# A change to a kernel

A Trainium2 kernel in Tile for eight cores. Each change is traced through the code before it is run; then its result is given, and at the end why.

## The inputs

From the reference program:

~~~python
kernel_name = 'mk_adj_resnorm_d4_adj_r2_817e0f'
~~~

The reference program's inputs, by name, type and shape, before any split over the cores:

~~~text
x: bfloat16 [2048, 256]
adj: bfloat16 [2048, 2048]
L0_gnn_W: bfloat16 [4, 64, 64]
L0_gnn_V: bfloat16 [4, 2, 64, 1]
L0_gnn_enc_bn_gamma: bfloat16 [256]
L0_gnn_enc_bn_beta: bfloat16 [256]
L0_gnn_enc_mlp_W: bfloat16 [256, 256]
L0_gnn_enc_mlp_b: bfloat16 [256]
L0_gnn_enc_mlp_bn_gamma: bfloat16 [256]
L0_gnn_enc_mlp_bn_beta: bfloat16 [256]
L0_gnn_dec_mlp_W: bfloat16 [256, 256]
L0_gnn_dec_mlp_b: bfloat16 [256]
L0_gnn_dec_mlp_bn_gamma: bfloat16 [256]
L0_gnn_dec_mlp_bn_beta: bfloat16 [256]
L1_gnn_W: bfloat16 [256, 256]
L2_gnn_Wq: bfloat16 [256, 256]
L2_gnn_bq: bfloat16 [256]
L2_gnn_Wk: bfloat16 [256, 256]
L2_gnn_bk: bfloat16 [256]
L2_gnn_Wv: bfloat16 [256, 256]
L2_gnn_bv: bfloat16 [256]
L3_gnn_W: bfloat16 [256, 256]
L3_gnn_b: bfloat16 [256]
~~~

## The kernel

This version passes the check below. Parts that the changes do not touch are left out, as marked.

~~~python
import concourse.bass as bass
from concourse import mybir
from concourse.kernels.custom_comms.operand import get_peer_info
from concourse.libnrt import ArmIdentity
from concourse.masks import make_identity
CORES = ("core_a", "core_b", "hbm")
AF = mybir.ActivationFunctionType
OP = mybir.AluOpType
AX = mybir.AxisListType
BF = mybir.dt.bfloat16
F32 = mybir.dt.float32
I32 = mybir.dt.int32
ET = mybir.EngineType
EPS_BN = 1e-6
EPS_LN = 1e-5
EPS_DEG = 1e-8
def input_shard_spec():
    return {"x": (CORES, None), "adj": (CORES, None)}
def kernel(tc, ins, outs):
    nc = tc.nc
    groups = [list(range(8))]
    out = outs[0]
    with tc.sbuf_pool(name="sb", bufs=1) as sb:
        def tile(shape, dt, name, tag=None, bufs=1):
            return sb.tile(shape, dt, name=name, tag=tag or name, bufs=bufs)
        recv = {}
        half = ([128, 8, 256], BF)
        for name, (shape, dt) in dict(
            f2=([128, 8, 256], BF), xw=([128, 8, 2, 4, 66], BF), st1=([128, 8, 12], F32),
            st2=([128, 8, 12], F32), h0=half, h1=half, st3=([128, 8, 12], F32), x10=half, x11=half,
            x2t0=half, x2t1=half, v=([128, 8, 2, 256], BF), x30=half, x31=half, o0=half, o1=half,
        ).items():
            recv[name] = tile(shape, dt, "g_" + name)
        names = list(recv)
        with tc.collective(replica_groups=groups, shared_outs=[t[120:128] if n == "f2" else t[:] for n, t in recv.items()], sems=len(names)) as cc:
            def gather(name, src, pattern="R p f -> S p R f", dst=None):
                sem = cc.sems[names.index(name)]
                dst = recv[name][:] if dst is None else dst
                inc = cc.remote_dma_broadcast_einops(dst, src, remote_sem=sem, repeat=pattern)
                cc.wait_inc(sem, inc, acquire=[dst])
                return recv[name]
            def collect(srcs, dst):
                by_place = {(a.logical, a.pa.rid): a.pa for a in (ArmIdentity(k, n=128) for k in range(128))}
                for arm in tc.SwitchCoreId([ET.Pool, ET.SP], n=128):
                    rank = arm.logical % 8
                    chip = [by_place[arm.logical - rank + r, arm.pa.rid] for r in range(8)]
                    routes = [get_peer_info(pa, chip[0]) for pa in chip]
                    if rank:
                        for name, src in srcs:
                            cc.remote_dma(recv[name][:, rank, :], src, remote_sem=cc.sems[names.index(name)], pid=routes[rank].peer_pid,
                                          routing_id=routes[rank].peer_routing_id, dma_engine_mask=routes[rank].peer_dma_mask)
                    else:
                        for c, (name, src) in enumerate(srcs):
                            nc.sync.dma_start(out=dst[:, c, 0], in_=src)
                        for c, (name, src) in enumerate(srcs):
                            got = recv[name][:, 1:8, :]
                            cc.wait_inc(cc.sems[names.index(name)], sum(bin(p.peer_dma_mask).count("1") for p in routes[1:]), acquire=[got])
                            nc.sync.dma_start(out=dst[:, c, 1:8], in_=got)
            with tc.manual_schedule(engines={ET.PE, ET.DVE, ET.Activation}):
                body(tc, nc, sb, tile, ins, out, gather, recv, collect)
def body(tc, nc, sb, tile, ins, out, gather, recv, collect):
    V, S, PE, G = nc.vector, nc.scalar, nc.tensor, nc.gpsimd
    def ts(out, in0, s1, op0, s2=None, op1=None):
        if op1 is None:
            V.tensor_scalar(out=out, in0=in0, scalar1=s1, scalar2=None, op0=op0)
        else:
            V.tensor_scalar(out=out, in0=in0, scalar1=s1, scalar2=s2, op0=op0, op1=op1)
    def tt(out, a, b, op, eng=None):
        (eng or V).tensor_tensor(out=out, in0=a, in1=b, op=op)
    def stt(out, a, s, b, op0, op1):
        V.scalar_tensor_tensor(out=out, in0=a, scalar=s, in1=b, op0=op0, op1=op1)
    wl = tile([128, 2, 64], BF, "wl")
    nc.scalar.dma_start(out=wl[:], in_=ins["L0_gnn_W"][:, :, :].rearrange("(c h) d e -> (h d) c e", h=2))
    vb = tile([128, 2, 2, 64], BF, "vb")
    for hh, eng in enumerate((nc.sync, nc.scalar)):
        eng.dma_start(out=vb[hh * 64:(hh + 1) * 64].rearrange("p c k e -> p c (k e)"),
                      in_=ins["L0_gnn_V"][:, :, :, :].rearrange("(c t) k d o -> t c (k d o)", t=2)[hh:hh + 1].to_broadcast([64, 2, 128]))
    x = tile([128, 2, 256], BF, "x")
    nc.sync.dma_start(out=x[:], in_=ins["x"][:, :].rearrange("(c p) f -> p c f", p=128))
    adj = tile([128, 2, 2048], BF, "adj")
    for q in range(2):
        nc.sync.dma_start(out=adj[:, :, q * 1024:(q + 1) * 1024], in_=ins["adj"][:, q * 1024:(q + 1) * 1024].rearrange("(c p) j -> p c j", p=128))
    wnames = ["L0_gnn_enc_mlp_W", "L0_gnn_dec_mlp_W", "L1_gnn_W", "L2_gnn_Wq", "L2_gnn_Wk", "L2_gnn_Wv", "L3_gnn_W"]
    vec_names = ["L0_gnn_enc_bn_gamma", "L0_gnn_enc_bn_beta", "L0_gnn_enc_mlp_b", "L0_gnn_enc_mlp_bn_gamma",
                 "L0_gnn_enc_mlp_bn_beta", "L0_gnn_dec_mlp_b", "L0_gnn_dec_mlp_bn_gamma", "L0_gnn_dec_mlp_bn_beta",
                 "L2_gnn_bq"]
    nv = len(vec_names)
    wall = tile([128, len(wnames), 2, 256], BF, "wall")
    wload = {n: wall[:, k] for k, n in enumerate(wnames)}
    vecs = tile([16, 256], BF, "vecs")
    rows = tile([1, 2, 256], BF, "rows")
# ... lines 92 to 96 left out
    S.activation(warm[:], ones[:, 0:2], AF.Sigmoid)
    ident = tile([128, 128], BF, "ident")
    make_identity(nc, ident[:])
    f2g = recv["f2"]
    G.memset(f2g[0:96], 0.0)
    G.memset(f2g[96:120], 0.0)
    bd = tile([128, 2, 128], BF, "bd")
    V.memset(bd[:], 0.0)
    xwo = tile([128, 2, 4, 66], BF, "xwo")
    V.memset(xwo[:, :, :, 64:66], 1.0)
    identf = tile([128, 8], F32, "identf")
    V.tensor_copy(identf[:], ident[:, 120:128])
    onecol = tile([128, 1], F32, "onecol")
    V.tensor_reduce(out=onecol[:], in_=identf[:, 4:8], axis=AX.X, op=OP.add)
    ident2 = tile([128, 128], BF, "ident2")
    ts(ident2[:], ident[:], 2.0, OP.mult)
    with tc.psum_pool(name="psA", bufs=1) as ps:
        def ptile(shape, dt, tag, bufs):
            return ps.tile(shape, dt, name=tag, tag=tag, bufs=bufs)
        def small(shape, dt):
            return ptile(shape, dt, "small", 2)
        def preheat(n):
            hz = small([128, 512], F32)
            for k in range(n):
                PE.matmul(hz[:], lhsT=ones[:], rhs=ones[:].unsqueeze(1).to_broadcast([128, 4, 128]), start=True, stop=True)
        preheat(6)
        px = small([128, 2, 2, 128], BF)
        for fc in range(2):
            for c in range(2):
                PE.transpose(px[:, fc, c, :], x[:, c, fc * 128:(fc + 1) * 128], ident[:])
        xt = tile([128, 2, 256], BF, "xt")
        S.copy(xt[:], px[:].rearrange("p a b c -> p a (b c)"))
        preheat(2)
        wvm = tile([128, 2, 2, 64], F32, "wvm")
        wvr = tile([128, 2, 2], F32, "wvr")
        tt(wvm[:], vb[:], wl[:].unsqueeze(2).to_broadcast([128, 2, 2, 64]), OP.mult)
        V.tensor_reduce(out=wvr[:], in_=wvm[:], axis=AX.X, op=OP.add)
        wvf = wv[:].rearrange("p a k b -> p (a k b)")
# ... lines 135 to 138 left out
        for hh in range(2):
            rws = slice(hh * 64, (hh + 1) * 64)
            o = (1 + hh) * 128 + 124 + hh
            V.tensor_copy(wvf[rws, o:o + 387:386], wvr[rws, :, 0])
        p = small([128, 256], F32)
        for c in range(2):
            PE.matmul(p[:], lhsT=wv[:, c, 0, :], rhs=xt[:, c, :], start=(c == 0), stop=(c == 1))
        f2 = tile([128, 256], BF, "f2")
        ts(f2[:], p[:], onecol[:, 0:1], OP.add)
        gather("f2", f2[120:128], dst=f2g[120:128])
        f1 = tile([128, 4, 256], BF, "f1", "f1")
        for c in range(2):
            p = small([128, 2, 256], F32)
            for hh in range(2):
                PE.matmul(p[:, hh, :], lhsT=wv[:, c, 1 + hh, :], rhs=xt[:, c, :], start=True, stop=True)
            if c == 0:
                tt(f1[:, 0:2, :], p[:], identf[:, 0:2].unsqueeze(2).to_broadcast([128, 2, 256]), OP.add)
            else:
                for hh in range(2):
                    S.activation(f1[:, 2 + hh, :], p[:, hh, :], AF.Identity, bias=identf[:, 2 + hh:3 + hh])
        for hh in range(2):
            rws = slice(hh * 64, (hh + 1) * 64)
            V.tensor_copy(bd[rws, :, hh * 64:(hh + 1) * 64], wl[rws, :, :])
        p = small([128, 2, 2, 128], F32)
        for c in range(2):
            for fc in range(2):
                PE.matmul(p[:, c, fc, :], lhsT=xt[:, fc, c * 128:(c + 1) * 128], rhs=bd[:, fc, :], start=True, stop=True)
        S.copy(xwo[:, :, :, 0:64], p[:].rearrange("p c f (h d) -> p c (f h) d", d=64))
        xwg = gather("xw", xwo[:], pattern="R p c h d -> S p R c h d")
        V.memset(wall[:, :, 0, 0:1], 0.0)
        for n in wnames[:2]:
            nc.sync.dma_start(out=wload[n], in_=ins[n][:, :].rearrange("(c p) f -> p c f", p=128))
        for k, n in enumerate(vec_names):
            nc.sync.dma_start(out=vecs[k:k + 1, :], in_=ins[n][:].unsqueeze(0))
        for n in wnames[2:]:
            nc.sync.dma_start(out=wload[n], in_=ins[n][:, :].rearrange("(c p) f -> p c f", p=128))
        for k, n in enumerate(("L2_gnn_bv", "L3_gnn_b")):
            nc.sync.dma_start(out=rows[:, k, :], in_=ins[n][:].unsqueeze(0))
        adjt = tile([128, 16, 256], BF, "adjt")
        def adj_transpose(q, c, copy):
            p = small([128, 4, 128], BF)
            for k in range(4):
                jc = 4 * q + k
                PE.transpose(p[:, k, :], adj[:, c, jc * 128:(jc + 1) * 128], ident[:])
            copy(adjt[:, 4 * q:4 * q + 4, c * 128:(c + 1) * 128], p[:])
        et = [tile([128, 16, 256], BF, "et%d" % h) for h in range(4)]
        nm01 = tile([128, 16, 256], BF, "nm01")
# ... lines 186 to 189 left out
        def z_group(g):
            h, q = divmod(g, 4)
            z = ptile([128, 4, 256], F32, "z", 2)
            for k in range(4):
                jc = 4 * q + k
                PE.matmul(z[:, k, :], lhsT=f2g[:, jc // 2, (jc % 2) * 128:(jc % 2 + 1) * 128], rhs=f1[:, h, :], start=True, stop=True)
            S.activation(et[h][:, 4 * q:4 * q + 4, :], z[:], AF.Sigmoid)
        def prod(h, q, eng=None):
            sl = slice(4 * q, 4 * q + 4)
            tt(et[h][:, sl, :], et[h][:, sl, :], adjt[:, sl, :], OP.mult, eng)
        def tree(h, n, eng=None):
            if n == 8:
                mx = mxs[h] = tile([128, 8, 256], BF, "mx%d" % h, "mx", 2)
                tt(mx[:], et[h][:, 0:8, :], et[h][:, 8:16, :], OP.max, eng)
            else:
                mx = mxs[h]
                tt(mx[:, 0:n, :], mx[:, 0:n, :], mx[:, n:2 * n, :], OP.max, eng)
        pmx = {}
        def max_transpose(h):
            p = pmx[h] = small([128, 2, 128], BF)
            for c in range(2):
                PE.transpose(p[:, c, :], mxs[h][:, 0, c * 128:(c + 1) * 128], ident[:])
        def max_diag(h):
            nm = tile([128, 2], F32, "nm%d" % h)
            V.tensor_reduce(out=nm[:], in_=pmx[h][:], axis=AX.X, op=OP.max, negate=True)
            for c in range(2):
                ts(dg[h][:, c, :], ident[:], nm[:, c:c + 1], OP.mult, 0.0, OP.min)
            ts(nmax[:, h, :], nm[:], 0.0, OP.min)
        mbs = {}
        def max_bcast_mm(h):
            mbs[h] = small([128, 256], F32)
            PE.matmul(mbs[h][:], lhsT=ones[:], rhs=dg[h][:].rearrange("p c i -> p (c i)"), start=True, stop=True)
        def max_bcast_copy(h):
            mb = tile([128, 256], BF, "mb%d" % h)
            V.tensor_copy(mb[:], mbs[h][:])
            mbs[h] = mb
        def sub(h, q):
            sl = slice(4 * q, 4 * q + 4)
            tt(et[h][:, sl, :], et[h][:, sl, :], mbs[h][:].unsqueeze(1).to_broadcast([128, 4, 256]), OP.add)
        def exp_sb(h, q):
            S.activation(et[h][:, 8 * q:8 * q + 8, :], et[h][:, 8 * q:8 * q + 8, :], AF.Exp)
        def exp_ps(h, q):
            db = dg[h][:].rearrange("p c i -> p (c i)").unsqueeze(1).to_broadcast([128, 2, 256])
            z = ptile([128, 4, 256], F32, "z", 2)
            for k in range(2):
                jc = 4 * q + 2 * k
                PE.matmul(z[:, 2 * k:2 * k + 2, :], lhsT=ident[:], rhs=et[h][:, jc:jc + 2, :], start=True, stop=False)
                PE.matmul(z[:, 2 * k:2 * k + 2, :], lhsT=ones[:], rhs=db, start=False, stop=True)
            S.activation(et[h][:, 4 * q:4 * q + 4, :], z[:], AF.Exp)
        acc, nmx = [], []
        def nonedge(c, qs):
            if 0 in qs:
                nmx.append(ptile([128, 4, 66], F32, "acc", 2))
            for jc in qs:
                PE.matmul(nmx[c][:], lhsT=nm01[:, jc, c * 128:(c + 1) * 128],
                          rhs=xwg[:, jc // 2, jc % 2, :, :].rearrange("p h d -> p (h d)"), start=(jc == 0), stop=(jc == 15))
        def att(h, qs=range(4)):
            for q in qs:
                for c in range(2):
                    if len(acc) <= c:
                        acc.append(ptile([128, 4, 66], F32, "acc", 2))
                    for jc in range(4 * q, 4 * q + 4):
                        PE.matmul(acc[c][:, h, 0:65], lhsT=et[h][:, jc, c * 128:(c + 1) * 128],
                                  rhs=xwg[:, jc // 2, jc % 2, h, 0:65], start=(jc == 0), stop=(jc == 15))
        nmxs = tile([128, 2, 4, 66], F32, "nmxs")
        araw = tile([128, 2, 4, 66], F32, "araw")
        def correct(h):
            for c in range(2):
                stt(araw[:, c, h, 0:65], nmxs[:, c, h, 0:65], wrow[:, h, c:c + 1], acc[c][:, h, 0:65], OP.mult, OP.subtract)
# ... lines 259 to 261 left out
        def finish(h0, h1):
            ts(r[:, :, h0:h1], araw[:, :, h0:h1, 64], -0.5, OP.min)
            V.reciprocal(r[:, :, h0:h1], r[:, :, h0:h1])
            for c in range(2):
                tt(xa[:, c, h0:h1], araw[:, c, h0:h1, 0:64], r[:, c, h0:h1].unsqueeze(2).to_broadcast([128, h1 - h0, 64]), OP.mult)
        def edge_only(h, q, eng=None):
            sl = slice(4 * q, 4 * q + 4)
            tt(et[h][:, sl, :], et[h][:, sl, :], nm01[:, sl, :], OP.mult, eng)
# ... lines 270 to 360 left out
        dd = tile([128, 4], F32, "dd")
# ... lines 362 to 378 left out
    with tc.psum_pool(name="psB", bufs=1, reuse_waits="tile") as ps:
        def small(shape, dt):
            return ps.tile(shape, dt, name="small", tag="small", bufs=4)
        def big(shape, dt):
            return ps.tile(shape, dt, name="big", tag="big", bufs=2)
        def wtile(shape, dt):
            return ps.tile(shape, dt, name="wt", tag="wt", bufs=1)
        hp = ps.tile([128, 512], F32, name="heat", tag="heat", bufs=1)
        def heat(n, gate=None):
            if gate is not None:
                PE.matmul(hp[0:1, 0:8], lhsT=gate.bitcast(BF)[:, 1:2], rhs=adj[:, 0, 0:8], start=True, stop=True)
            for k in range(n):
                PE.matmul(hp[:], lhsT=ident[:], rhs=adj[:, k % 2, 0:512], start=True, stop=True)
        def transposed(n):
            wt = tile([128, 2, 256], BF, "t_" + n)
            p = big([128, 2, 2, 128], BF)
            for a in range(2):
                for b in range(2):
                    PE.transpose(p[:, b, a, :], wload[n][:, a, b * 128:(b + 1) * 128], ident[:])
            S.copy(wt[:], p[:].rearrange("p a b c -> p a (b c)"))
            return wt
        def to_cols(src):
            res = []
            for fc in range(2):
                p = small([128, 2, 128], BF)
                for c in range(2):
                    PE.transpose(p[:, c, :], src[:, c, fc * 128:(fc + 1) * 128], ident[:])
                res.append(p[:].rearrange("p a b -> p (a b)"))
            return res
        def rsqrt_steps(out, var, eps, fold, name):
            n = out.shape[1]
            t = tile([128, 6, n], F32, name + "_rs")
            v, y, f, u, q = (t[:, k, :] for k in range(5))
            return [
                lambda: ts(v, var, eps, OP.add) if isinstance(eps, float) else tt(v, var, eps, OP.add),
                lambda: ts(y.bitcast(I32), v.bitcast(I32), -0.5, OP.mult, float(0x5F1FFFF9), OP.add),
                lambda: tt(u, y, y, OP.mult),
                lambda: ts(f, y, -0.6941095198745708, OP.mult) if fold is None else stt(f, y, -0.6941095198745708, fold, OP.mult, OP.mult),
                lambda: tt(u, u, v, OP.mult),
                lambda: stt(q, u, -3.346113, u, OP.add, OP.mult),
                lambda: stt(q, q, 4.440480, u, OP.add, OP.mult),
                lambda: stt(out, q, -3.533617, f, OP.add, OP.mult),
            ]
        def rsqrt(out, var, eps, fold, name):
            for step in rsqrt_steps(out, var, eps, fold, name):
                step()
# ... lines 425 to 429 left out
        def vec(n):
            return vt[:, :, vec_names.index(n)]
        def bn_send(tag, srcs):
            st = tile([128, 2, 6], F32, "st_" + tag)
            for c in range(2):
                V.bn_stats(st[:, c, :], srcs[c])
            return gather(tag, st[:].rearrange("p a b -> p (a b)"))
        def bn_coef(tag, g, gamma, beta):
            mv = tile([128, 2, 2], F32, "mv_" + tag)
            sc = tile([128, 2], F32, "s_" + tag)
            nmean = tile([128, 2], F32, "nmean_" + tag)
            gv = g[:].rearrange("p r (c k) -> p c r k", c=2)
            for c in range(2):
                V.bn_aggr(mv[:, c, :], gv[:, c])
            if tag == "st3":
                heat(5, mv[:, 1, 1:2])
            steps = rsqrt_steps(sc[:], mv[:, :, 1], EPS_BN, vec(gamma), "bn_" + tag)
            for step in steps[:2]:
                step()
            ts(nmean[:], mv[:, :, 0], -1.0, OP.mult)
            for step in steps[2:]:
                step()
            t = tile([128, 2], F32, "t_" + tag)
            for c in range(2):
                stt(t[:, c:c + 1], nmean[:, c:c + 1], sc[:, c:c + 1], vec(beta)[:, c:c + 1], OP.mult, OP.add)
            return [sc[:, c:c + 1] for c in range(2)], [t[:, c:c + 1] for c in range(2)]
        def affine(dst, src, s, t):
            ts(dst[:, 0, :], src[0], s[0], OP.mult, t[0], OP.add)
            S.activation(dst[:, 1, :], src[1], AF.Identity, bias=t[1], scale=s[1])
        def linear_t(w, src, add=None):
            res = []
            for ec in range(2):
                p = small([128, 256], F32)
                if add is not None:
                    PE.matmul(p[:], lhsT=ident[:], rhs=add[:, ec, :], start=True, stop=False)
                for k in range(2):
                    PE.matmul(p[:], lhsT=w[:, k, ec * 128:(ec + 1) * 128], rhs=src[:, k, :], start=(add is None and k == 0), stop=(k == 1))
                res.append(p)
            return res
        def elu(dst, u, full, b, name):
            m = tile([128, 2, 256], F32, name + "_m", "elu_m", 1)
            e = tile([128, 2, 256], F32, name + "_e", "elu_e", 1)
            d = tile([128, 2, 256], F32, name + "_d", "elu_d", 1)
            if b is None:
                ts(m[:, 0], u[0][:], 0.0, OP.min)
                S.activation(m[:, 1], u[1][:], AF.Relu, scale=-1.0)
                bm = [-1.0, -1.0]
            else:
                ts(m[:, 0], u[0][:], b[0][:, 0:1], OP.add, 0.0, OP.min)
                S.activation(m[:, 1], u[1][:], AF.Relu, bias=b[2][:, 1:2], scale=-1.0)
                bm = [b[1][:, c:c + 1] for c in range(2)]
            heat(4)
            S.activation(e[:, 0], m[:, 0], AF.Exp)
            S.activation(e[:, 1], m[:, 1], AF.Exp, scale=-1.0)
            stt(d[:, 0], full[0][:], bm[0], m[:, 0], OP.add, OP.subtract)
            stt(d[:, 1], full[1][:], bm[1], m[:, 1], OP.add, OP.add)
            for c in range(2):
                tt(dst[:, c], d[:, c], e[:, c], OP.add)
        def bias_cols(n):
            t = tile([128, 2, 2], F32, "b_" + n)
            ts(t[:, 0, :], vec(n), -1.0, OP.add)
            ts(t[:, 1, :], vec(n), -1.0, OP.mult)
            return vec(n), t[:, 0, :], t[:, 1, :]
        xct = to_cols(xa[:].rearrange("p c h d -> p c (h d)"))
        g1 = bn_send("st1", xct)
        wenct = transposed("L0_gnn_enc_mlp_W")
        heat(1)
        p = wtile([128, 2, 128], BF)
        for c in range(2):
            PE.transpose(p[:, c, :], bd[:, c, :], ident[:])
        bdt = tile([128, 2, 128], BF, "bdt")
        S.copy(bdt[:], p[:])
        ts(flag[:], araw[:, :, 0, 64], -0.5, OP.is_lt)
        rp = tile([128, 2, 4], F32, "rp")
        stt(rp[:], r[:], -1.0, flag[:].unsqueeze(2).to_broadcast([128, 2, 4]), OP.mult, OP.mult)
        dfl = tile([128, 2, 128], BF, "dfl")
        for c in range(2):
            ts(dfl[:, c, :], ident[:], flag[:, c:c + 1], OP.mult)
        pf = wtile([128, 256], F32)
        PE.matmul(pf[:], lhsT=ones[:], rhs=dfl[:].rearrange("p c i -> p (c i)"), start=True, stop=True)
        wdect = transposed("L0_gnn_dec_mlp_W")
        heat(1)
        wqt = transposed("L2_gnn_Wq")
        heat(1)
        wkt = transposed("L2_gnn_Wk")
        heat(6)
        ddi = tile([128, 4], F32, "ddi")
        steps = rsqrt_steps(ddi[:], dd[:], 0.0, None, "deg")
        for k in range(8):
            steps[k]()
            if k == 1:
                edge_only(1, 0)
        s1, t1 = bn_coef("st1", g1, "L0_gnn_enc_bn_gamma", "L0_gnn_enc_bn_beta")
        xnt = tile([128, 2, 256], BF, "xnt")
        affine(xnt, xct, s1, t1)
        benc = bias_cols("L0_gnn_enc_mlp_b")
        bdec = bias_cols("L0_gnn_dec_mlp_b")
# ... lines 527 to 533 left out
        hg = []
        for c in range(2):
            p = small([128, 2, 128], BF)
            for fc in range(2):
                PE.transpose(p[:, fc, :], ht[:, fc, c * 128:(c + 1) * 128], ident[:])
            (V.tensor_copy if c else S.copy)(hr[:, c, :], p[:].rearrange("p a b -> p (a b)"))
            hg.append(gather("h%d" % c, hr[:, c, :]))
            if c == 0:
                g2 = bn_send("st2", [ht[:, c, :] for c in range(2)])
        edge_only(1, 3)
        for q in range(4):
            edge_only(3, q)
        w3t = transposed("L3_gnn_W")
        heat(6)
        s2, t2 = bn_coef("st2", g2, "L0_gnn_enc_mlp_bn_gamma", "L0_gnn_enc_mlp_bn_beta")
        t2f = tile([128, 2, 256], F32, "t2f", "f1")
        for c in range(2):
            ts(t2f[:, c, :], pf[:], t2[c], OP.mult)
        di = [ddi[:, k:k + 1] for k in range(4)]
        dsq = tile([128, 4], F32, "dsq")
        tt(dsq[:], dd[:], ddi[:], OP.mult)
        edd = tile([128, 4], F32, "edd")
        ts(edd[:], dd[:], EPS_LN, OP.mult)
        yr = tile([128, 2, 4, 64], BF, "yr")
        ac = [big([128, 4, 64], F32) for c in range(2)]
        for cj in range(2):
            for c in range(2):
                for h in range(4):
                    for rk in range(8):
                        PE.matmul(ac[c][:, h, :], lhsT=et[h][:, 2 * rk + cj, c * 128:(c + 1) * 128],
                                  rhs=hg[cj][:, rk, h * 64:(h + 1) * 64], start=(cj == 0 and rk == 0 and h == 0), stop=(cj == 1 and rk == 7),
                                  skip_group_check=True)
        for c in range(2):
            tt(yr[:, c], ac[c][:], rp[:, c, :].unsqueeze(2).to_broadcast([128, 4, 64]), OP.mult)
        p = to_cols(yr[:].rearrange("p c h d -> p c (h d)"))
        yt = tile([128, 2, 256], BF, "yt")
        u = []
        for c in range(2):
            stt(yt[:, c, :], p[c], s2[c], t2f[:, c, :], OP.mult, OP.add)
            u.append(small([128, 256], F32))
            PE.matmul(u[c][:], lhsT=bdt[:, c, :], rhs=yt[:, c, :], start=True, stop=True)
        yct = tile([128, 2, 256], BF, "yct")
        elu(yct, u, u, None, "elu2")
        u = linear_t(wdect, yct)
        full = linear_t(wdect, yct, yct)
        gt = tile([128, 2, 256], F32, "gt")
        elu(gt, u, full, bdec, "elu3")
        g3 = bn_send("st3", [gt[:, c, :] for c in range(2)])
        heat(5)
        s3, t3 = bn_coef("st3", g3, "L0_gnn_dec_mlp_bn_gamma", "L0_gnn_dec_mlp_bn_beta")
        zt = tile([128, 2, 256], BF, "zt")
        affine(zt, [gt[:, c, :] for c in range(2)], s3, t3)
        pre = []
        for c in range(2):
            p = big([128, 256], F32)
            PE.matmul(p[:], lhsT=ident[:], rhs=x[:, c, :], start=True, stop=False, skip_group_check=True)
            pre.append(p)
        for fc in range(2):
            for c in range(2):
                PE.matmul(pre[c][:, fc * 128:(fc + 1) * 128], lhsT=zt[:, fc, c * 128:(c + 1) * 128], rhs=ident[:],
                          start=False, stop=(fc == 1), skip_group_check=True)
        def ln_stats(pre, eps, fold, name, heat=heat):
            mv = tile([128, 2, 2], F32, name + "_mv")
            st = tile([128, 2, 6], F32, name + "_st")
            y = tile([128, 2], F32, name + "_y")
            for c in range(2):
                V.bn_stats(st[:, c, :], pre[c])
            for c in range(2):
                V.bn_aggr(mv[:, c, :], st[:, c, :])
            heat(dict(ln1=9, ln2=11, ln3=10, ln4=0)[name])
            rsqrt(y[:], mv[:, :, 1], eps, fold, name)
            return [mv[:, c, 0:1] for c in range(2)], y
        def normalize(dst, pre, m, y):
            ts(dst, pre, m, OP.subtract, y, OP.mult)
        m, y = ln_stats([p[:] for p in pre], EPS_LN, ddi[:, 0:2], "ln1")
        x1s = tile([128, 2, 256], BF, "x1s")
        x1g = []
        for c in range(2):
            normalize(x1s[:, c, :], pre[c][:], m[c], y[:, c:c + 1])
            x1g.append(gather("x1%d" % c, x1s[:, c, :]))
        x1q = tile([128, 2, 256], F32, "x1q")
        yq = tile([128, 2], F32, "ln1_yq")
        tt(yq[:], y[:], dd[:, 0:2], OP.mult)
        for c in range(2):
            normalize(x1q[:, c, :], pre[c][:], m[c], yq[:, c:c + 1])
        p = wtile([128, 2, 256], F32)
        for dc in range(2):
            for ec in range(2):
                PE.matmul(p[:, dc, :], lhsT=wqt[:, ec, dc * 128:(dc + 1) * 128], rhs=wkt[:, ec, :], start=(ec == 0), stop=(ec == 1))
        mqk = tile([128, 2, 256], BF, "mqk")
        S.mul(mqk[:], p[:], 1.0 / 16.0)
        bqb = tile([128, 2], BF, "bqb")
        S.copy(bqb[:], vec("L2_gnn_bq"))
        p = wtile([128, 2], F32)
        for kc in range(2):
            for ec in range(2):
                PE.matmul(p[:, kc:kc + 1], lhsT=wkt[:, ec, kc * 128:(kc + 1) * 128], rhs=bqb[:, ec:ec + 1], start=(ec == 0), stop=(ec == 1))
        gb = tile([128, 2], F32, "gb")
        S.mul(gb[:], p[:], 1.0 / 16.0)
        p = wtile([128, 256], F32)
        PE.matmul(p[:], lhsT=ones[0:1, :], rhs=rows[:, 1, :], start=True, stop=True)
        b3b = tile([128, 256], F32, "b3b")
        S.copy(b3b[:], p[:])
        heat(5)
        def adj_times(g, own, name):
            p = [big([128, 256], F32) for fc in range(2)]
            if own is not None:
                for c in range(2):
                    for fc in range(2):
                        PE.matmul(p[fc][:, c * 128:(c + 1) * 128], lhsT=own[:, c, fc * 128:(fc + 1) * 128], rhs=ident[:],
                                  start=(c == 0), stop=False, skip_group_check=True)
            for c in range(2):
                for fc in range(2):
                    for rk in range(8):
                        PE.matmul(p[fc][:], lhsT=g[c][:, rk, fc * 128:(fc + 1) * 128], rhs=adjt[:, 2 * rk + c, :],
                                  start=(own is None and c == 0 and rk == 0), stop=(c == 1 and rk == 7), skip_group_check=True)
            yt = tile([128, 2, 256], BF, name)
            V.tensor_copy(yt[:, 0, :], p[0][:])
            S.copy(yt[:, 1, :], p[1][:])
            return yt
        def linear_r(src, w, add=()):
            ps_ = [small([128, 256], F32) for c in range(2)]
            for c in range(2):
                for k, a in enumerate(add):
                    PE.matmul(ps_[c][:], lhsT=ident[:], rhs=a[:, c, :], start=(k == 0), stop=False)
            for fc in range(2):
                for c in range(2):
                    PE.matmul(ps_[c][:], lhsT=src[:, fc, c * 128:(c + 1) * 128], rhs=w[:, fc, :], start=(fc == 0 and not add), stop=(fc == 1))
            return ps_
        y1t = adj_times(x1g, x1s, "y1t")
        p = linear_r(y1t, wload["L1_gnn_W"])
        pre = tile([128, 2, 256], F32, "pre2")
        for c in range(2):
            stt(pre[:, c, :], p[c][:], 0.0, x1q[:, c, :], OP.max, OP.add)
        m, y = ln_stats([pre[:, c, :] for c in range(2)], edd[:, 0:2], None, "ln2")
        x2b = tile([128, 2, 256], BF, "x2b")
        x2t = tile([128, 2, 2, 128], BF, "x2t")
        x2tg = []
        heat(1)
        for c in range(2):
            normalize(x2b[:, c, :], pre[:, c, :], m[c], y[:, c:c + 1])
            p = small([128, 2, 128], BF)
            for fc in range(2):
                PE.transpose(p[:, fc, :], x2b[:, c, fc * 128:(fc + 1) * 128], ident[:])
            (V.tensor_copy if c else S.copy)(x2t[:, c], p[:])
            if c:
                heat(2)
            x2tg.append(gather("x2t%d" % c, x2t[:, c].rearrange("p a b -> p (a b)")))
        x2 = tile([128, 2, 256], F32, "x2", "gt")
        p = small([128, 2, 256], F32)
        for kc in range(2):
            for c in range(2):
# ... lines 686 to 688 left out
        for c in range(2):
            ts(gtt[:, c, :], p[:, c, :], gb[:, c:c + 1], OP.add)
        p = small([128, 2, 256], F32)
        for c in range(2):
            for fc in range(2):
                PE.matmul(p[:, c, :], lhsT=x2t[:, c, fc, :], rhs=wload["L2_gnn_Wv"][:, fc, :], start=(fc == 0), stop=False)
            PE.matmul(p[:, c, :], lhsT=ones[0:1, :], rhs=rows[:, 0, :], start=False, stop=True)
        vo = tile([128, 2, 256], BF, "vo")
        S.copy(vo[:], p[:])
        vg = gather("v", vo[:], pattern="R p c f -> S p R c f")
        for c in range(2):
            normalize(x2[:, c, :], pre[:, c, :], m[c], y[:, c:c + 1])
    with tc.psum_pool(name="psC", bufs=1, reuse_waits="tile") as ps:
        pt = tile([128, 16, 2, 128], BF, "pt")
        rs = tile([128, 2], F32, "rs")
        pre = tile([128, 2, 256], F32, "pre3", "x1q")
        sps, nms = {}, {}
        prs = [tile([128, 2048], BF, "pr%d" % c, "mx", 2) for c in range(2)]
        rqs = [tile([128, 4], F32, "rq%d" % c) for c in range(2)]
        mqs = [tile([128, 4], F32, "mq%d" % c) for c in range(2)]
        def bias(c, q):
            cj, r4 = divmod(q, 2)
            p = sps[c, q] = ps.tile([128, 512], F32, name="s", tag="s", bufs=7)
            av = adj[:, c, :].rearrange("p (r j i) -> p r j i", j=2, i=128)[:, 4 * r4:4 * r4 + 4, cj, :]
            PE.matmul(p[:], lhsT=ident2[:], rhs=av, start=True, stop=False)
        def score(c, q):
            cj, r4 = divmod(q, 2)
            p = sps[c, q]
            for kc in range(2):
                kv = x2tg[cj][:].rearrange("p r (k i) -> p r k i", k=2)[:, 4 * r4:4 * r4 + 4, kc, :]
                PE.matmul(p[:], lhsT=gtt[:, kc, c * 128:(c + 1) * 128], rhs=kv, start=False, stop=(kc == 1))
            V.tensor_reduce(out=mqs[c][:, q:q + 1], in_=p[:], axis=AX.X, op=OP.max)
        def row_max(c):
            nms[c] = tile([128, 1], F32, "l2nm%d" % c)
            V.tensor_reduce(out=nms[c][:], in_=mqs[c][:], axis=AX.X, op=OP.max, negate=True)
        def soft(c, q):
            S.activation(prs[c][:, q * 512:(q + 1) * 512], sps[c, q][:], AF.Exp, bias=nms[c][:, 0:1], accum_out=rqs[c][:, q:q + 1])
        def flip(c, q, copy):
            p = ps.tile([128, 4, 128], BF, name="tp", tag="s", bufs=7)
            for k in range(4):
                PE.transpose(p[:, k, :], prs[c][:, (4 * q + k) * 128:(4 * q + k + 1) * 128], ident[:])
            copy(pt[:, 4 * q:4 * q + 4, c, :], p[:])
        ops = ps.tile([128, 2, 256], F32, name="o", tag="o", bufs=1)
        op = [ops[:, c, :] for c in range(2)]
        def attend(c, q):
            for k in range(4 * q, 4 * q + 4):
                cj, rk = divmod(k, 8)
                PE.matmul(op[c], lhsT=pt[:, k, c, :], rhs=vg[:, rk, cj, :], start=(k == 0), stop=(k == 15))
        def divide(c):
            V.tensor_reduce(out=rs[:, c:c + 1], in_=rqs[c][:], axis=AX.X, op=OP.add)
            V.reciprocal(rs[:, c:c + 1], rs[:, c:c + 1])
        def residual(c):
            stt(pre[:, c, :], op[c], rs[:, c:c + 1], x2[:, c, :], OP.mult, OP.add)
        for q in range(4):
            bias(0, q)
        for q in range(3):
            bias(1, q)
        for q in range(4):
            score(0, q)
        row_max(0)
        for q in range(3):
            score(1, q)
        for q in range(4):
            soft(0, q)
        bias(1, 3)
        score(1, 3)
        row_max(1)
        for q in range(4):
            soft(1, q)
        for q in range(4):
            flip(0, q, V.tensor_copy)
        divide(0)
        for q in range(4):
            attend(0, q)
        residual(0)
        flip(1, 0, V.tensor_copy)
        flip(1, 1, V.tensor_copy)
        attend(1, 0)
        flip(1, 2, V.tensor_copy)
        attend(1, 1)
        flip(1, 3, V.tensor_copy)
        divide(1)
        attend(1, 2)
        attend(1, 3)
        residual(1)
    with tc.psum_pool(name="psD", bufs=1, reuse_waits="tile") as ps:
        def small(shape, dt):
            return ps.tile(shape, dt, name="small", tag="small", bufs=3)
        def big(shape, dt):
            return ps.tile(shape, dt, name="big", tag="big", bufs=2)
        hp = ps.tile([128, 512], F32, name="heat", tag="heat", bufs=1)
        def heat(n, gate=None):
            if gate is not None:
                PE.matmul(hp[0:1, 0:8], lhsT=gate.bitcast(BF)[:, 1:2], rhs=adj[:, 0, 0:8], start=True, stop=True)
            for k in range(n):
                PE.matmul(hp[:], lhsT=ident[:], rhs=adj[:, k % 2, 0:512], start=True, stop=True)
        m, y = ln_stats([pre[:, c, :] for c in range(2)], EPS_LN, ddi[:, 2:4], "ln3", heat)
        x3s = tile([128, 2, 256], BF, "x3s")
        x3g = []
        for c in range(2):
            normalize(x3s[:, c, :], pre[:, c, :], m[c], y[:, c:c + 1])
            x3g.append(gather("x3%d" % c, x3s[:, c, :]))
        x3q = tile([128, 2, 256], F32, "x3q", "pre2")
        x3h = tile([128, 2, 256], BF, "x3h")
        x3l = tile([128, 2, 256], BF, "x3l")
        yq = tile([128, 2], F32, "ln3_yq")
        tt(yq[:], y[:], dd[:, 2:4], OP.mult)
        heat(6, yq[:, 0:1])
        for c in range(2):
            normalize(x3q[:, c, :], pre[:, c, :], m[c], yq[:, c:c + 1])
            stt(x3q[:, c, :], b3b[:], dsq[:, 2 + c:3 + c], x3q[:, c, :], OP.mult, OP.add)
            V.tensor_copy(x3h[:, c, :], x3q[:, c, :])
            tt(x3l[:, c, :], x3q[:, c, :], x3h[:, c, :], OP.subtract)
        y3t = adj_times(x3g, None, "y3t")
        p = linear_r(y3t, w3t, (x3h, x3l))
        m, y = ln_stats([p[c][:] for c in range(2)], edd[:, 2:4], None, "ln4")
        x4 = tile([128, 2, 256], BF, "x4")
        ov = out[:, :].rearrange("(r c p) f -> p c r f", p=128, c=2)
        for c in range(2):
            normalize(x4[:, c, :], p[c][:], m[c], y[:, c:c + 1])
        collect([("o%d" % c, x4[:, c, :]) for c in range(2)], ov)
~~~

## The check

Each version is built for the chip and then run in the instruction-level simulator with its race detector on. The run must end, and the outputs must be finite and agree with the reference within bounds. A version can fail by a data race, a semaphore race, a deadlock, NaN or inf, wrong values, a read of memory that it has not written, or a refusal by the build. The simulator fills memory that was never written with NaN and refuses most reads of bytes that still belong to an earlier tile. Tile gives a tile its slot at its first write; tiles of one tag take their slots in the order in which the code first writes them, while other ready work may be reordered; a deadlock over slots is found when the kernel is built.

## Change 1, to the kernel above

~~~diff
--- before.py
+++ after.py
@@ -110,6 +110,8 @@
     V.tensor_reduce(out=onecol[:], in_=identf[:, 4:8], axis=AX.X, op=OP.add)
     ident2 = tile([128, 128], BF, "ident2")
     ts(ident2[:], ident[:], 2.0, OP.mult)
+    nmean = tile([128, 128], BF, "nmean")
+    V.memset(nmean[:], -1.0 / 256.0)
     with tc.psum_pool(name="psA", bufs=1) as ps:
         def ptile(shape, dt, tag, bufs):
             return ps.tile(shape, dt, name=tag, tag=tag, bufs=bufs)
@@ -546,6 +548,16 @@
         w3t = transposed("L3_gnn_W")
         heat(6)
         s2, t2 = bn_coef("st2", g2, "L0_gnn_enc_mlp_bn_gamma", "L0_gnn_enc_mlp_bn_beta")
+        w1 = wload["L1_gnn_W"]
+        p = small([128, 2, 256], F32)
+        for k in range(2):
+            PE.matmul(p[:, k, :], lhsT=ident[:], rhs=w1[:, k, :], start=True, stop=False)
+            for j in range(2):
+                PE.matmul(p[:, k, :], lhsT=nmean[:], rhs=w1[:, j, :], start=False, stop=(j == 1))
+        w1h = tile([128, 2, 256], BF, "w1h")
+        w1l = tile([128, 2, 256], BF, "w1l")
+        S.copy(w1h[:], p[:])
+        tt(w1l[:], p[:], w1h[:], OP.subtract)
         t2f = tile([128, 2, 256], F32, "t2f", "f1")
         for c in range(2):
             ts(t2f[:, c, :], pf[:], t2[c], OP.mult)
@@ -579,7 +591,12 @@
         gt = tile([128, 2, 256], F32, "gt")
         elu(gt, u, full, bdec, "elu3")
         g3 = bn_send("st3", [gt[:, c, :] for c in range(2)])
-        heat(5)
+        pw = [small([128, 256], F32) for c in range(2)]
+        for c in range(2):
+            for k in range(4):
+                PE.matmul(pw[c][:], lhsT=xt[:, k // 2, c * 128:(c + 1) * 128], rhs=(w1h, w1l)[k % 2][:, k // 2, :],
+                          start=(k == 0), stop=False)
+        heat(2)
         s3, t3 = bn_coef("st3", g3, "L0_gnn_dec_mlp_bn_gamma", "L0_gnn_dec_mlp_bn_beta")
         zt = tile([128, 2, 256], BF, "zt")
         affine(zt, [gt[:, c, :] for c in range(2)], s3, t3)
@@ -592,15 +609,20 @@
             for c in range(2):
                 PE.matmul(pre[c][:, fc * 128:(fc + 1) * 128], lhsT=zt[:, fc, c * 128:(c + 1) * 128], rhs=ident[:],
                           start=False, stop=(fc == 1), skip_group_check=True)
-        def ln_stats(pre, eps, fold, name, heat=heat):
+        for c in range(2):
+            for k in range(4):
+                PE.matmul(pw[c][:], lhsT=zt[:, k // 2, c * 128:(c + 1) * 128], rhs=(w1h, w1l)[k % 2][:, k // 2, :],
+                          start=False, stop=(k == 3))
+        def ln_stats(pre, eps, fold, name, prep=None):
             mv = tile([128, 2, 2], F32, name + "_mv")
             st = tile([128, 2, 6], F32, name + "_st")
             y = tile([128, 2], F32, name + "_y")
             for c in range(2):
+                if prep is not None:
+                    prep(c)
                 V.bn_stats(st[:, c, :], pre[c])
-            for c in range(2):
                 V.bn_aggr(mv[:, c, :], st[:, c, :])
-            heat(dict(ln1=9, ln2=11, ln3=10, ln4=0)[name])
+            heat(dict(ln1=5, ln2=11)[name])
             rsqrt(y[:], mv[:, :, 1], eps, fold, name)
             return [mv[:, c, 0:1] for c in range(2)], y
         def normalize(dst, pre, m, y):
@@ -609,7 +631,10 @@
         x1s = tile([128, 2, 256], BF, "x1s")
         x1g = []
         for c in range(2):
-            normalize(x1s[:, c, :], pre[c][:], m[c], y[:, c:c + 1])
+            if c:
+                S.activation(x1s[:, c, :], pw[c][:], AF.Identity, scale=y[:, c:c + 1])
+            else:
+                ts(x1s[:, c, :], pw[c][:], y[:, c:c + 1], OP.mult)
             x1g.append(gather("x1%d" % c, x1s[:, c, :]))
         x1q = tile([128, 2, 256], F32, "x1q")
         yq = tile([128, 2], F32, "ln1_yq")
@@ -635,37 +660,19 @@
         b3b = tile([128, 256], F32, "b3b")
         S.copy(b3b[:], p[:])
         heat(5)
-        def adj_times(g, own, name):
-            p = [big([128, 256], F32) for fc in range(2)]
-            if own is not None:
-                for c in range(2):
-                    for fc in range(2):
-                        PE.matmul(p[fc][:, c * 128:(c + 1) * 128], lhsT=own[:, c, fc * 128:(fc + 1) * 128], rhs=ident[:],
-                                  start=(c == 0), stop=False, skip_group_check=True)
-            for c in range(2):
-                for fc in range(2):
-                    for rk in range(8):
-                        PE.matmul(p[fc][:], lhsT=g[c][:, rk, fc * 128:(fc + 1) * 128], rhs=adjt[:, 2 * rk + c, :],
-                                  start=(own is None and c == 0 and rk == 0), stop=(c == 1 and rk == 7), skip_group_check=True)
-            yt = tile([128, 2, 256], BF, name)
-            V.tensor_copy(yt[:, 0, :], p[0][:])
-            S.copy(yt[:, 1, :], p[1][:])
-            return yt
-        def linear_r(src, w, add=()):
-            ps_ = [small([128, 256], F32) for c in range(2)]
-            for c in range(2):
-                for k, a in enumerate(add):
-                    PE.matmul(ps_[c][:], lhsT=ident[:], rhs=a[:, c, :], start=(k == 0), stop=False)
-            for fc in range(2):
-                for c in range(2):
-                    PE.matmul(ps_[c][:], lhsT=src[:, fc, c * 128:(c + 1) * 128], rhs=w[:, fc, :], start=(fc == 0 and not add), stop=(fc == 1))
-            return ps_
-        y1t = adj_times(x1g, x1s, "y1t")
-        p = linear_r(y1t, wload["L1_gnn_W"])
+        def adj_block(p, g, c, cj, start=False):
+            for rk in range(8):
+                PE.matmul(p[c][:], lhsT=adjt[:, 2 * rk + cj, c * 128:(c + 1) * 128], rhs=g[cj][:, rk, :],
+                          start=(start and rk == 0), stop=(cj == 1 and rk == 7))
+        p = [big([128, 256], F32) for c in range(2)]
+        for c in range(2):
+            PE.matmul(p[c][:], lhsT=ident[:], rhs=x1s[:, c, :], start=True, stop=False)
+        for cj in range(2):
+            for c in range(2):
+                adj_block(p, x1g, c, cj)
         pre = tile([128, 2, 256], F32, "pre2")
-        for c in range(2):
-            stt(pre[:, c, :], p[c][:], 0.0, x1q[:, c, :], OP.max, OP.add)
-        m, y = ln_stats([pre[:, c, :] for c in range(2)], edd[:, 0:2], None, "ln2")
+        m, y = ln_stats([pre[:, c, :] for c in range(2)], edd[:, 0:2], None, "ln2",
+                        lambda c: stt(pre[:, c, :], p[c][:], 0.0, x1q[:, c, :], OP.max, OP.add))
         x2b = tile([128, 2, 256], BF, "x2b")
         x2t = tile([128, 2, 2, 128], BF, "x2t")
         x2tg = []
@@ -723,11 +730,15 @@
             V.tensor_reduce(out=nms[c][:], in_=mqs[c][:], axis=AX.X, op=OP.max, negate=True)
         def soft(c, q):
             S.activation(prs[c][:, q * 512:(q + 1) * 512], sps[c, q][:], AF.Exp, bias=nms[c][:, 0:1], accum_out=rqs[c][:, q:q + 1])
-        def flip(c, q, copy):
-            p = ps.tile([128, 4, 128], BF, name="tp", tag="s", bufs=7)
+        fps = {}
+        def flip(c, q):
+            if q % 2 == 0:
+                fps[c, q // 2] = ps.tile([128, 2, 4, 128], BF, name="tp", tag="s", bufs=7)
+            p = fps[c, q // 2]
             for k in range(4):
-                PE.transpose(p[:, k, :], prs[c][:, (4 * q + k) * 128:(4 * q + k + 1) * 128], ident[:])
-            copy(pt[:, 4 * q:4 * q + 4, c, :], p[:])
+                PE.transpose(p[:, q % 2, k, :], prs[c][:, (4 * q + k) * 128:(4 * q + k + 1) * 128], ident[:])
+        def unload(c, q):
+            V.tensor_copy(pt[:, 4 * q:4 * q + 4, c, :], fps[c, q // 2][:, q % 2])
         ops = ps.tile([128, 2, 256], F32, name="o", tag="o", bufs=1)
         op = [ops[:, c, :] for c in range(2)]
         def attend(c, q):
@@ -739,6 +750,41 @@
             V.reciprocal(rs[:, c:c + 1], rs[:, c:c + 1])
         def residual(c):
             stt(pre[:, c, :], op[c], rs[:, c:c + 1], x2[:, c, :], OP.mult, OP.add)
+        mv3 = tile([128, 2, 2], F32, "ln3_mv")
+        st3 = tile([128, 2, 6], F32, "ln3_st")
+        y3 = tile([128, 2], F32, "ln3_y")
+        nm3 = tile([128, 2], F32, "ln3_nm")
+        xc = tile([128, 2, 256], BF, "xc")
+        xct = tile([128, 2, 2, 128], BF, "xct3")
+        x3s = tile([128, 2, 256], BF, "x3s")
+        x3g, xws = [], []
+        steps3 = [rsqrt_steps(y3[:, c:c + 1], mv3[:, c, 1:2], EPS_LN, ddi[:, 2 + c:3 + c], "ln3%d" % c) for c in range(2)]
+        def ln3_stats(c):
+            V.bn_stats(st3[:, c, :], pre[:, c, :])
+            V.bn_aggr(mv3[:, c, :], st3[:, c, :])
+            ts(nm3[:, c:c + 1], mv3[:, c, 0:1], -1.0, OP.mult)
+            S.activation(xc[:, c, :], pre[:, c, :], AF.Identity, bias=nm3[:, c:c + 1])
+        def ln3_flip(c):
+            p = ps.tile([128, 2, 128], BF, name="xp", tag="s", bufs=7)
+            for fc in range(2):
+                PE.transpose(p[:, fc, :], xc[:, c, fc * 128:(fc + 1) * 128], ident[:])
+            S.copy(xct[:, c], p[:])
+        def ln3_linear(c):
+            p = ps.tile([128, 256], F32, name="xw", tag="s", bufs=7)
+            for fc in range(2):
+                PE.matmul(p[:], lhsT=xct[:, c, fc, :], rhs=w3t[:, fc, :], start=(fc == 0), stop=(fc == 1))
+            xws.append(p)
+        def ln3_send(c):
+            S.activation(x3s[:, c, :], xws[c][:], AF.Identity, scale=y3[:, c:c + 1])
+            x3g.append(gather("x3%d" % c, x3s[:, c, :]))
+        heats = []
+        def heat(n, gate=None):
+            if not heats:
+                heats.append(ps.tile([128, 512], F32, name="heat", tag="s", bufs=7))
+            if gate is not None:
+                PE.matmul(heats[0][0:1, 0:8], lhsT=gate.bitcast(BF)[:, 1:2], rhs=adj[:, 0, 0:8], start=True, stop=True)
+            for k in range(n):
+                PE.matmul(heats[0][:], lhsT=ident[:], rhs=adj[:, k % 2, 0:512], start=True, stop=True)
         for q in range(4):
             bias(0, q)
         for q in range(3):
@@ -748,62 +794,99 @@
         row_max(0)
         for q in range(3):
             score(1, q)
-        for q in range(4):
-            soft(0, q)
+        soft(0, 0)
+        soft(0, 1)
         bias(1, 3)
+        flip(0, 0)
+        flip(0, 1)
+        unload(0, 0)
+        unload(0, 1)
         score(1, 3)
         row_max(1)
+        soft(0, 2)
+        soft(0, 3)
+        flip(0, 2)
+        attend(0, 0)
+        attend(0, 1)
+        unload(0, 2)
+        flip(0, 3)
+        unload(0, 3)
+        attend(0, 2)
         for q in range(4):
             soft(1, q)
-        for q in range(4):
-            flip(0, q, V.tensor_copy)
         divide(0)
-        for q in range(4):
-            attend(0, q)
+        attend(0, 3)
+        flip(1, 0)
+        flip(1, 1)
+        unload(1, 0)
+        unload(1, 1)
+        attend(1, 0)
         residual(0)
-        flip(1, 0, V.tensor_copy)
-        flip(1, 1, V.tensor_copy)
-        attend(1, 0)
-        flip(1, 2, V.tensor_copy)
+        flip(1, 2)
+        unload(1, 2)
+        ln3_stats(0)
         attend(1, 1)
-        flip(1, 3, V.tensor_copy)
+        flip(1, 3)
+        ln3_flip(0)
+        for step in steps3[0][:4]:
+            step()
+        unload(1, 3)
+        attend(1, 2)
         divide(1)
-        attend(1, 2)
+        for step in steps3[0][4:]:
+            step()
         attend(1, 3)
+        ln3_linear(0)
         residual(1)
-    with tc.psum_pool(name="psD", bufs=1, reuse_waits="tile") as ps:
-        def small(shape, dt):
-            return ps.tile(shape, dt, name="small", tag="small", bufs=3)
-        def big(shape, dt):
-            return ps.tile(shape, dt, name="big", tag="big", bufs=2)
-        hp = ps.tile([128, 512], F32, name="heat", tag="heat", bufs=1)
-        def heat(n, gate=None):
-            if gate is not None:
-                PE.matmul(hp[0:1, 0:8], lhsT=gate.bitcast(BF)[:, 1:2], rhs=adj[:, 0, 0:8], start=True, stop=True)
-            for k in range(n):
-                PE.matmul(hp[:], lhsT=ident[:], rhs=adj[:, k % 2, 0:512], start=True, stop=True)
-        m, y = ln_stats([pre[:, c, :] for c in range(2)], EPS_LN, ddi[:, 2:4], "ln3", heat)
-        x3s = tile([128, 2, 256], BF, "x3s")
-        x3g = []
-        for c in range(2):
-            normalize(x3s[:, c, :], pre[:, c, :], m[c], y[:, c:c + 1])
-            x3g.append(gather("x3%d" % c, x3s[:, c, :]))
+        ln3_send(0)
+        heat(4)
+        ln3_stats(1)
+        ln3_flip(1)
+        for step in steps3[1]:
+            step()
+        ln3_linear(1)
+        heat(4)
+        ln3_send(1)
         x3q = tile([128, 2, 256], F32, "x3q", "pre2")
         x3h = tile([128, 2, 256], BF, "x3h")
         x3l = tile([128, 2, 256], BF, "x3l")
         yq = tile([128, 2], F32, "ln3_yq")
-        tt(yq[:], y[:], dd[:, 2:4], OP.mult)
-        heat(6, yq[:, 0:1])
-        for c in range(2):
-            normalize(x3q[:, c, :], pre[:, c, :], m[c], yq[:, c:c + 1])
+        tt(yq[:], y3[:], dd[:, 2:4], OP.mult)
+        for c in range(2):
+            normalize(x3q[:, c, :], pre[:, c, :], mv3[:, c, 0:1], yq[:, c:c + 1])
             stt(x3q[:, c, :], b3b[:], dsq[:, 2 + c:3 + c], x3q[:, c, :], OP.mult, OP.add)
             V.tensor_copy(x3h[:, c, :], x3q[:, c, :])
             tt(x3l[:, c, :], x3q[:, c, :], x3h[:, c, :], OP.subtract)
-        y3t = adj_times(x3g, None, "y3t")
-        p = linear_r(y3t, w3t, (x3h, x3l))
-        m, y = ln_stats([p[c][:] for c in range(2)], edd[:, 2:4], None, "ln4")
+    with tc.psum_pool(name="psD", bufs=1, reuse_waits="tile") as ps:
+        p = [ps.tile([128, 256], F32, name="big", tag="big", bufs=2) for c in range(2)]
+        for c in range(2):
+            adj_block(p, x3g, c, 0, start=True)
+        for c in range(2):
+            for a in (x3h, x3l):
+                PE.matmul(p[c][:], lhsT=ident[:], rhs=a[:, c, :], start=False, stop=False)
+        for c in range(2):
+            adj_block(p, x3g, c, 1)
         x4 = tile([128, 2, 256], BF, "x4")
+        mv = tile([128, 2, 2], F32, "ln4_mv")
+        st = tile([128, 2, 6], F32, "ln4_st")
+        y = tile([128, 2], F32, "ln4_y")
+        nb = tile([128, 1], F32, "ln4_nb")
+        s0, s1 = (rsqrt_steps(y[:, c:c + 1], mv[:, c, 1:2], edd[:, 2 + c:3 + c], None, "ln4%d" % c) for c in range(2))
+        V.bn_stats(st[:, 0, :], p[0][:])
+        V.bn_aggr(mv[:, 0, :], st[:, 0, :])
+        s0[0]()
+        s0[1]()
+        V.bn_stats(st[:, 1, :], p[1][:])
+        s0[2]()
+        s0[3]()
+        V.bn_aggr(mv[:, 1, :], st[:, 1, :])
+        for k in range(4, 8):
+            s0[k]()
+            s1[k - 4]()
+        ts(nb[:], mv[:, 0, 0:1], -1.0, OP.mult, y[:, 0:1], OP.mult)
+        S.activation(x4[:, 0, :], p[0][:], AF.Identity, bias=nb[:, 0:1], scale=y[:, 0:1])
+        for k in range(4, 8):
+            s1[k]()
+        normalize(x4[:, 1, :], p[1][:], mv[:, 1, 0:1], y[:, 1:2])
         ov = out[:, :].rearrange("(r c p) f -> p c r f", p=128, c=2)
-        for c in range(2):
-            normalize(x4[:, c, :], p[c][:], m[c], y[:, c:c + 1])
         collect([("o%d" % c, x4[:, c, :]) for c in range(2)], ov)
~~~

### Trace

1. Hunks in order.
 - New SBUF constant `nmean` [128,128] bf16, value -1/256.
 - After `s2, t2`: one psB `small` tile, then `w1h`, `w1l`.
 - After `g3`: two `small` tiles `pw` opened with `xt`; `heat(5)` becomes `heat(2)`.
 - `pw` closed with `zt`; `ln_stats` loses its `heat` parameter and gains `prep`.
 - `x1s` is read from `pw`.
 - `adj_times` and `linear_r` give way to `adj_block` over two `big` tiles.
 - psC: `flip` shares one bank per pair, `unload` is split off, and LN3 helpers and `heat` use tag `s`.
 - psC's issue order is rewritten. psD keeps only `big`, with LN4 written out.

2. First-layer algebra. `w1` plus `nmean` times both halves gives W minus its column mean over 256 inputs: two K=128 matmuls, each weighted -1/256, exact in bf16. The mean of (x+z) then drops out of (x+z)@Wc, so `pw` times `y` equals the normalized row times W. For k=0..3, `k // 2` picks fc 0,0,1,1 and `k % 2` picks `w1h`, `w1l`. `xt` is [feature, fc, node], so `lhsT=xt[:, k // 2, c*128:...]` puts nodes on partitions. `zt` has the same layout.

3. Accumulation bits. The w1 tile is [128,2,256] fp32, exactly 2 KiB. Group k=0 ends with j=1 before k=1's `start=True` clears the bank's bits; the data stay, since the Trainium skill's PSUM page says only bits are cleared. `pw[0]` and `pw[1]` are separate tiles of one padded bank each. Between `stop=False` and the `zt` matmuls the PE writes only the heat bank and `big`, so neither open group loses its bits.

4. `small` slots in psB, bufs 4, rotating from the w1 tile: w1 s0; `to_cols` s1,s2; `u` s3,s0; the second `u` s1,s2; `full` s3,s0; `pw` s1,s2. Could `pw` wait for something behind it? Its predecessors in s1,s2 are read by `ts(m[:, 0]...)` and the Relu in `elu3`, before `bn_send("st3")`. The next smalls are the x2t transposes in s3,s0, whose `full` readers are the `stt(d...)` lines; then the gtt tile needs s1, freed by the x1s reads. No cycle appears.

5. Names. Does `heat` in `ln_stats` resolve wrongly, given that `heat` is redefined in psC? The only remaining calls are "ln1" and "ln2", both inside psB before that definition, and both keys are in the dict. The lambda reads `p` and `pre` at call time, when `p` is the pair of `big` tiles and `pre` is "pre2"; `ln_stats` shadows only its own argument. `bn_coef` keeps its own local `nmean`.

6. `xt` now lives until the `pw` matmuls. Its tag is its own name with one buffer. Lines 135–138, 186–189, 270–360 and 527–533 are partly left out; no printed line reuses the tag.

7. `adj_block`: `lhsT=adjt[:, 2*rk+cj, c*128:...]` is [j, i], the rhs is [j, 256 features], the output is [i, 256]. x1: the identity matmul has `start=True` per bank; rk 0..7 at cj=0, then cj=1, with stop at rk=7. x3: `start=True` at cj=0, rk=0; then `x3h`, `x3l`; then cj=1. The old path added `x1s` for x1 and no own term for x3, so both sums match. The previous `big` pair `pre` is last read by the x1q normalize, which waits on nothing later.

8. Tag `s`, bufs 7: sps(0,0..3) s0–s3, sps(1,0..2) s4–s6, then bias(1,3) s0 after soft(0,0), f00 s1 after soft(0,1); f01, f10 and f11 take the slots freed by soft(0,2), soft(0,3) and unload(0,1), and xp0, xw0, heat, xp1 and xw1 take slots freed later. Each freeing read is issued earlier on its queue. Queue check: PE flip(0,0) needs softs that need only row_max(0); soft(1,·) needs row_max(1), which needs score(1,3) after flip(0,1), and none of those needs soft(1,·). It runs forward.

9. Shared bank. `fps` [128,2,4,128] bf16 is 2 KiB. flip(0,3) writes half 1 while unload(0,2) reads half 0: do PE and DVE collide? The Trainium skill's PSUM page makes any same bank and quadrant a collision, disjoint columns included. Tile's bank-level dependency orders different engines within one tile, and unload(0,2) is traced first, so flip(0,3) waits. The transposes never accumulate, and each has unit step and even runs.

10. `ops` holds both op[0] and op[1]. Now attend(1,0), with `start=True`, precedes residual(0). attend(0,3) has already finished op[0]'s group, so the cleared bits cost nothing and the data remain. residual(0) against attend(1,1) is the same bank and is ordered by Tile.

11. LN3. `nm3` is -mean, `xc` is bf16, transposed, then times `w3t`, which is already transposed, as `linear_r` had it; the scale y3 carries the `ddi` fold. `steps3[0]` ends before `ln3_send(0)`, `steps3[1]` before `ln3_send(1)`. `gather` uses the same x30, x31 buffers and semaphores once each. `yq`, `x3q` and its tag "pre2" follow the last pre2 read.

12. LN4. s0 starts after mv[:,0]; s1 starts at k=4, after the aggregate of mv[:,1]. `nb` = -m*y follows s0[7]; normalize follows s1[7]. The generator yields two lists with separate scratch tiles, ln40 and ln41. ScalarE takes per-partition scale and bias, and no GpSimd operand is in PSUM.

13. SBUF grows by `nmean` 256 B, `w1h`, `w1l`, `xc`, `xct` at 1 KiB each, and a little scratch; `y1t` and `y3t` return 2 KiB. Growth is small.

14. No fault survives. The riskiest new access is flip(0,3) beside unload(0,2) in one bank, closed by `p = fps[c, q // 2]` being a single tile under bank tracking. The remaining doubt is the late life of `xt` through the omitted lines. The forecast is a pass.

Verdict before the run: it passes the check (chance of passing: 82 in 100).

### Result

The version passed the check.

## Why change 1 passed

A near version deadlocked:

~~~text
concourse.bass_interp.DeadlockException: Deadlock detected!
Tile wt_955 (needed by I-956, InstMatmult from kernel.py::554) is waiting for a slot of tag 'wt' (without tag= or offset=, a tile's tag is its name) of pool 'psB' (bufs=1); all of that tag's slots are held by wt_800.
If the tiles on a line above must be live at the same time, raise bufs= for their tag or give some of them another tag.
Core 0, ins I-957, InstMatmult from kernel.py::556 deadlocked waiting for instruction I-956, InstMatmult from kernel.py::554 to start in instruction I-957
[cut]
~~~

From that version to this one:

~~~diff
--- before.py
+++ after.py
@@ -550,5 +550,5 @@
         s2, t2 = bn_coef("st2", g2, "L0_gnn_enc_mlp_bn_gamma", "L0_gnn_enc_mlp_bn_beta")
         w1 = wload["L1_gnn_W"]
-        p = wtile([128, 2, 256], F32)
+        p = small([128, 2, 256], F32)
         for k in range(2):
             PE.matmul(p[:, k, :], lhsT=ident[:], rhs=w1[:, k, :], start=True, stop=False)
~~~

The place where the near version broke is the PSUM tile for the centred weights, `p = small([128, 2, 256], F32)`, placed between `bn_coef("st2", ...)` and `ts(t2f[:, c, :], pf[:], t2[c], OP.mult)`.

At that point `pf = wtile([128, 256], F32)` is still live, because its reads are the `t2f` lines below. Tag `wt` has `bufs=1`. PE, DVE and Activation are under `tc.manual_schedule`, so DVE keeps the written order: `tt(w1l[:], p[:], w1h[:], OP.subtract)` comes before the `t2f` reads.

The near version took the tile with `wtile`. Its first matmul, I-956, then needs the slot held by wt_800, which is `pf`: the one slot of the tag stays with `pf` until the `t2f` reads. That slot is freed by the `t2f` reads, which sit behind `tt(w1l...)` on DVE, which needs the matmuls. I-957, the next matmul, waits for I-956. The message states the slot wait and I-957's wait; the DVE leg comes from the code.

Tag `small` has `bufs=4`, and `pf` is not among its tiles. Every printed reader of an earlier `small` tile is written above the new one, so no printed read it waits for lies behind it. The tiles of lines 527 to 533 are left out.

The deciding rule, from the code and the message: when all of a tag's slots are held, one must be freed by accesses that do not follow the new tile's own writes or consumers on an in-order queue.

The trace in hindsight. Step 4 decided the slot question for `pw` and the later `small` tiles; its rotation recounts correctly from s0 through `pw` in s1,s2. It took w1 in s0 as given and did not ask what freed that slot, nor noticed `pf` still held in `wt`, which the near version shows to be the live hazard. Any `small` tiles of lines 527 to 533, ahead of w1, are left out, so that check could be made only in part.

Step 14 put the chief risk at flip(0,3) beside unload(0,2); the deadlock came elsewhere. The pass settles, in the simulator, the doubt in steps 6 and 14 about the late life of `xt`. Behaviour on a chip: not run.

To carry over. When a change inserts a PSUM tile between another tile's write and its last read, check that its tag does not have to wait for that tile's slot, and whether the freeing read comes after the new tile's own consumer on the same in-order engine.
